# A change to a kernel

A Trainium2 kernel in Tile for eight cores. Each change is traced through the code before it is run; then its result is given, and at the end why.

## The inputs

From the reference program:

~~~python
kernel_name = 'mk_xattn_ffn_d1_seqx_r4_9c85bd'
~~~

The reference program's inputs, by name, type and shape, before any split over the cores:

~~~text
x: bfloat16 [8, 512, 256]
ctx_1024: bfloat16 [8, 512, 256]
L0_xattn_Wq: bfloat16 [256, 256]
L0_xattn_Wkv: bfloat16 [256, 512]
L0_xattn_Wo: bfloat16 [256, 256]
L0_xattn_rel_bias: bfloat16 [32, 16]
L0_ffn_gate_weight: bfloat16 [32, 256]
L0_ffn_e_score_correction_bias: bfloat16 [32]
L0_ffn_experts_gate_up: bfloat16 [32, 256, 256]
L0_ffn_experts_down: bfloat16 [32, 256, 128]
L0_ffn_shared_gate_w: bfloat16 [256, 256]
L0_ffn_shared_up_w: bfloat16 [256, 256]
L0_ffn_shared_down_w: bfloat16 [256, 256]
~~~

## The kernel

This version passes the check below.

~~~python
import numpy as np
import ml_dtypes
from contextlib import ExitStack
from concourse import bass, mybir
from concourse.libnrt import PhysicalAddress, get_dma_mask_from_physical, logical_to_physical_core_id
BF = mybir.dt.bfloat16
F16 = mybir.dt.float16
F32 = mybir.dt.float32
ALU = mybir.AluOpType
ACT = mybir.ActivationFunctionType
AX = mybir.AxisListType
ENG = mybir.EngineType
NH, D, E, NE = 16, 16, 256, 32
NPB = 3
NSP = 2
def input_shard_spec():
    ax = ("core_a", "core_b", "hbm")
    return {"x": (ax, None, None), "ctx_1024": (ax, None, None)}
def _bucket(rel):
    rel = np.asarray(rel)
    b = (rel > 0).astype(np.int64) * 16
    a = np.abs(rel)
    af = np.maximum(a, 1).astype(np.float32)
    large = 8 + (np.log(af / np.float32(8)).astype(np.float32) / np.float32(np.log(16.0)) * np.float32(8)).astype(np.int32)
    large = np.minimum(large, 15)
    return b + np.where(a < 8, a, large)
def _const_bucket():
    c = np.zeros((32, 512), np.float32)
    i = np.arange(511)
    c[_bucket(255 - i), i] = 1.0
    return c.astype(ml_dtypes.bfloat16)
def _const_flip():
    return np.eye(128, dtype=np.float32)[::-1].astype(ml_dtypes.bfloat16)
def _const_ident():
    return np.eye(128, dtype=np.float32).astype(np.float16)
def _const_mask():
    p = np.arange(128)
    return ((p[:, None] % 64) // 16 == np.arange(4)[None]).astype(np.float32)
def _const_sel():
    c = np.zeros((32, 8, 128), np.float32)
    for e in range(8):
        c[e, e] = 1.0
    return c.reshape(32, 1024).astype(ml_dtypes.bfloat16)
def kernel(tc, ins, outs):
    nc = tc.nc
    x_d, ctx_d, out_d = ins["x"], ins["ctx_1024"], outs[0]
    wq_d, wkv_d, wo_d, rb_d = ins["L0_xattn_Wq"], ins["L0_xattn_Wkv"], ins["L0_xattn_Wo"], ins["L0_xattn_rel_bias"]
    gate_d, gb_d = ins["L0_ffn_gate_weight"], ins["L0_ffn_e_score_correction_bias"]
    egu_d, ed_d = ins["L0_ffn_experts_gate_up"], ins["L0_ffn_experts_down"]
    sg_d, su_d, sd_d = ins["L0_ffn_shared_gate_w"], ins["L0_ffn_shared_up_w"], ins["L0_ffn_shared_down_w"]
    cb_d = nc.inline_tensor(_const_bucket(), name="c_bucket")
    cf_d = nc.inline_tensor(_const_flip(), name="c_flip")
    ci_d = nc.inline_tensor(_const_ident(), name="c_ident")
    cs_d = nc.inline_tensor(_const_sel(), name="c_sel")
    cm_d = nc.inline_tensor(_const_mask(), name="c_mask")
    with ExitStack() as st:
        cp = st.enter_context(tc.sbuf_pool(name="cp", bufs=1))
        dp = st.enter_context(tc.tile_pool(name="dp", bufs=1, space=bass.MemoryType.DRAM))
        wk = st.enter_context(tc.sbuf_pool(name="wk", bufs=3))
        psm = st.enter_context(tc.psum_pool(name="psm", bufs=1))
        pso = st.enter_context(tc.psum_pool(name="pso", bufs=2))
        pp = st.enter_context(tc.sbuf_pool(name="pp", bufs=8))
        hp = st.enter_context(tc.sbuf_pool(name="hp", bufs=4))
        zz = cp.tile([128, 512], BF, name="zz")
        nc.vector.memset(zz[:], 0.0)
        xt = cp.tile([128, 4, E], BF, name="xt")
        ctx = cp.tile([128, 4, E], BF, name="ctx")
        xv = x_d[:].rearrange("b (t p) h -> p (b t) h", p=128)
        cb = cp.tile([32, 512], BF, name="cb")
        rb = cp.tile([32, 16], BF, name="rb")
        flip = cp.tile([128, 128], BF, name="flip")
        ident = cp.tile([128, 128], F16, name="ident")
        msk = cp.tile([128, 4], F32, name="msk")
        wkv = cp.tile([128, 2, 512], BF, name="wkv")
        wq = cp.tile([128, 2, 256], BF, name="wq")
        wo = cp.tile([128, 2, 256], BF, name="wo")
        selE = cp.tile([128, 8, 128], BF, name="selE")
        cTs = [cp.tile([128, 256], BF, name=f"cT{h}") for h in range(2)]
        gbB = cp.tile([128, 32], BF, name="gbB")
        bfar = cp.tile([128, 2, 2, 4], BF, name="bfar")
        nc.vector.memset(bfar[:], 0.0)
        efar = cp.tile([128, 2, 16], BF, name="efar")
        onesF = cp.tile([128, 17, 32], BF, name="onesF")
        nc.gpsimd.memset(onesF[:], 0.0)
        va3 = cp.tile([128, 2, 2, 4, 32], F16, name="va3")
        nc.gpsimd.memset(va3[:], 0.0)
        nh = cp.tile([128, 2], F32, name="nh")
        nc.vector.memset(nh[:], -0.5)
        eps = cp.tile([128, 1], F32, name="eps")
        nc.vector.memset(eps[:], 1e-5)
        one1 = cp.tile([128, 128], BF, name="one1")
        nc.vector.memset(one1[:], 1.0)
        nc.vector.memset(selE[:], 0.0)
        for h in range(2):
            nc.vector.memset(cTs[h][:], 0.0)
        onesS = cp.tile([128, 2, 32], BF, name="onesS")
        va = cp.tile([128, 4, 2, 2, 4, 32], F16, name="va")
        for s in range(2):
            nc.vector.memset(onesS[:, s, 16 * s:16 * s + 16], 1.0)
            nc.vector.memset(onesS[:, s, 16 - 16 * s:32 - 16 * s], 0.0)
            nc.vector.memset(va[:, :, :, s, :, 16 - 16 * s:32 - 16 * s], 0.0)
        gT = cp.tile([128, 2, 32], BF, name="gT")
        sgT = cp.tile([128, 2, 256], BF, name="sgT")
        suT = cp.tile([128, 2, 256], BF, name="suT")
        sdT = cp.tile([128, 2, 256], BF, name="sdT")
        wgu = [cp.tile([128, 2, 1024], BF, name=f"wgu{i}") for i in range(8)]
        wd = [cp.tile([128, 1, 1024], BF, name=f"wd{i}") for i in range(8)]
        every = [cp.tile([128, 2, 8, E], BF, name=f"every{h}") for h in range(2)]
        ctxT = cp.tile([128, 2, 512], BF, name="ctxT")
        kr = [cp.tile([128, 512], F16, name=f"kr{c}") for c in range(2)]
        kT = [cp.tile([128, 4, 512], F16, name=f"kT{c}") for c in range(2)]
        qT = [cp.tile([128, 2, 256], F16, name=f"qT{h}") for h in range(2)]
        T = [cp.tile([128, 4, 384], BF, name=f"T{i}") for i in range(4)]
        ew = cp.tile([16, 512], BF, name="ew")
        attnT = [[cp.tile([128, 256], F16, name=f"attnT{h}{c}") for c in range(2)] for h in range(2)]
        xhT = [cp.tile([128, 2, 256], F16, name=f"xhT{h}") for h in range(2)]
        xlT = [cp.tile([128, 2, 256], F16, name=f"xlT{h}") for h in range(2)]
        cB = [cp.tile([128, 32, 256], BF, name=f"cB{h}") for h in range(2)]
        res = [cp.tile([128, 2, E], BF, name=f"res{h}") for h in range(2)]
        rcs = {(h, c): cp.tile([128, 256], F32, name=f"rc{h}{c}") for h in range(2) for c in range(2)}
        def stats(srcs, h):
            mv = wk.tile([128, 2, 2], F32, name="mv")
            s6s = []
            for i, s in enumerate(srcs):
                s6 = wk.tile([128, 6], F32, name="s6")
                nc.vector.bn_stats(s6[:], s)
                s6s.append(s6)
            for i in range(2):
                nc.vector.bn_aggr(mv[:, i, :], s6s[i][:])
            rs = wk.tile([128, 2], F32, name="rs")
            if h == 0:
                nc.scalar.activation(rs[:], mv[:, :, 1], ACT.Ln, bias=eps[:])
                nc.scalar.activation(rs[:], rs[:], ACT.Exp, scale=-0.5)
            else:
                va_ = wk.tile([128, 2], F32, name="va_")
                nc.vector.tensor_scalar(va_[:], mv[:, :, 1], 1e-5, None, ALU.add)
                nc.gpsimd.tensor_tensor(rs[:], va_[:], nh[:], ALU.pow)
            return mv, rs
        ms = tc.manual_schedule(engines={ENG.PE, ENG.Activation, ENG.DVE, ENG.Pool, ENG.SP})
        ms.__enter__()
        nc.sync.dma_start(out=xt[:, 0:2, :], in_=xv[:, 0:2, :])
        nc.scalar.dma_start(out=ctx[:], in_=ctx_d[:].rearrange("b (t p) h -> p (b t) h", p=128))
        nc.gpsimd.dma_start(out=rb[:], in_=rb_d[:])
        nc.sync.dma_start(out=flip[:], in_=cf_d[:])
        nc.scalar.dma_start(out=wkv[:], in_=wkv_d[:].rearrange("(c p) n -> p c n", p=128))
        nc.gpsimd.dma_start(out=cb[:], in_=cb_d[:])
        for side, row in ((0, 15), (1, 31)):
            nc.gpsimd.dma_start(out=efar[:, side, :], in_=rb_d[row:row + 1, :].broadcast_to([128, 16]))
        nc.scalar.preload_act_table_set("natural_log_exp_and_others")
        nc.sync.dma_start(out=ident[:], in_=ci_d[:])
        nc.sync.dma_start(out=wq[:], in_=wq_d[:].rearrange("(c p) n -> p c n", p=128))
        nc.sync.dma_start(out=msk[:], in_=cm_d[:])
        for side, row in ((0, 15), (1, 31)):
            nc.gpsimd.dma_start(out=bfar[0:128:64, side, :, :], in_=rb_d[row:row + 1, :].rearrange("o (c r a) -> (o r) c a", c=2, r=2))
        nc.sync.dma_start(out=xt[:, 2:4, :], in_=xv[:, 2:4, :])
        def mt(shape, dt):
            return psm.tile(shape, dt, name="mt")
        xns = {}
        def xstats(h):
            xs = [xt[:, 2 * h + i, :] for i in range(2)]
            xns[h] = (xs,) + stats(xs, h)
        def xnorm(h):
            xs, mv, rs = xns[h]
            xn = wk.tile([128, 2, E], F16, name="xn", bufs=2)
            for i in range(2):
                nc.vector.tensor_scalar(xn[:, i, :], xs[i], mv[:, i, 0:1], rs[:, i:i + 1], ALU.subtract, ALU.mult)
            xns[h] = xn
        def xtrans(h):
            xn = xns[h]
            xnT = wk.tile([128, 2, 256], F16, name="xnT", bufs=2)
            tp = mt([128, 2, 256], F16)
            for i in range(2):
                for c in range(2):
                    nc.tensor.transpose(tp[:, c, 128 * i:128 * i + 128], xn[:, i, 128 * c:128 * c + 128], ident[:])
            nc.vector.tensor_copy(xnT[:], tp[:])
            xns[h] = xnT
        def qproj(h, kp0=None):
            xnT = xns[h]
            qp = mt([128, 2, 256], F32)
            for c in range(2):
                for cc in range(2):
                    nc.tensor.matmul(qp[:, c, :], wq[:, cc, 128 * c:128 * c + 128], xnT[:, cc, :],
                                     start=(c == 0 and cc == 0), stop=(cc == 1), skip_group_check=True)
            for c in range(2):
                nc.vector.tensor_copy(qT[h][:, c], qp[:, c])
            if h == 0:
                for a in (0, 2):
                    nc.vector.tensor_scalar(kT[0][:, a, 256:512], kp0[:, 256:512], msk[:, a:a + 1], None, ALU.mult)
        def kproj(c, kp):
            for cc in range(2):
                nc.tensor.matmul(kp[:], wkv[:, cc, 128 * c:128 * c + 128], ctxT[:, cc, :], start=(cc == 0), stop=(cc == 1))
        def kmask(c, a):
            nc.gpsimd.tensor_tensor(kT[c][:, a, :], kr[c][:], msk[:, a:a + 1].broadcast_to([128, 512]), ALU.mult)
        def vproj(kb, vp):
            for c in range(2):
                nc.tensor.matmul(vp[:], ctxT[:, c, 128 * kb:128 * kb + 128], wkv[:, c, 256:512], start=(c == 0), stop=(c == 1))
            return vp
        def vevac(kb, vp):
            vv = vp[:].rearrange("p (c m s d) -> p c m s d", c=2, m=4, s=2)
            nc.vector.tensor_copy(va[:, kb, :, 0, :, 0:16], vv[:, :, :, 0, :])
            nc.vector.tensor_copy(va[:, kb, :, 1, :, 16:32], vv[:, :, :, 1, :])
        with tc.psum_pool(name="ps0", bufs=2) as ps0:
            jk = mt([128, 512], F32)
            def warm(n):
                for _ in range(n):
                    nc.tensor.matmul(jk[:], zz[:, 0:128], zz[:], start=True, stop=True, skip_group_check=True)
            warm(7)
            xstats(0)
            rbp = cp.tile([32, 2, 2, 2, 2], BF, name="rbp")
            for c in range(2):
                nc.vector.tensor_copy(rbp[:, c], rb[:, 8 * c:8 * c + 8].rearrange("b (r a s) -> b s a r", r=2, a=2))
            for c in range(2):
                tp = ps0.tile([128, 512], BF, name="tp")
                for t in range(4):
                    nc.tensor.transpose(tp[:, 128 * t:128 * t + 128], ctx[:, t, 128 * c:128 * c + 128], flip[:])
                nc.scalar.copy(ctxT[:, c, :], tp[:])
            xnorm(0)
            nc.scalar.activation(efar[:], efar[:], ACT.Exp)
            wps = ps0.tile([16, 512], F32, name="kp")
            kp0 = psm.tile([128, 512], F32, name="accA")
            xtrans(0)
            nc.tensor.matmul(wps[0:16, :], rbp[:].rearrange("b c s a r -> b (c s a r)"), cb[:], start=True, stop=True)
            nc.scalar.activation(ew[:], wps[0:16, :], ACT.Exp)
            for a in range(4):
                r = ew[a:a + 1, :]
                nc.sync.dma_start(out=T[0][:, a, :], in_=bass.AP(r.tensor, r.offset, [list(r.ap[0]), [1, 128], [1, 384]]))
            wscr = dp.tile([16, 512], BF, name="wscr")
            nc.sync.dma_start(out=wscr[:], in_=ew[:])
            nc.sync.dma_start(out=wo[:], in_=wo_d[:].rearrange("(c p) n -> p c n", p=128))
            nc.sync.dma_start(out=selE[0:32], in_=cs_d[:].rearrange("k (e p) -> k e p", e=8))
            nc.sync.dma_start(out=gbB[:], in_=gb_d[:].unsqueeze(0).broadcast_to([128, 32]))
            base = wscr[:]
            for i in range(1, 4):
                nc.sync.dma_start(out=T[i][:], in_=bass.AP(base.tensor, base.offset + 4 * i * 512, [[1, 128], [512, 4], [1, 384]]))
            nc.sync.dma_start_transpose(out=gT[:], in_=gate_d[:])
            nc.sync.dma_start_transpose(out=sgT[:], in_=sg_d[:])
            nc.sync.dma_start_transpose(out=suT[:], in_=su_d[:])
            nc.sync.dma_start_transpose(out=sdT[:], in_=sd_d[:])
            for i in range(8):
                nc.sync.dma_start_transpose(out=wgu[i][:], in_=egu_d[4 * i:4 * i + 4].rearrange("e i h -> (e i) h"))
                nc.sync.dma_start_transpose(out=wd[i][:], in_=ed_d[4 * i:4 * i + 4].rearrange("e h i -> (e h) i"))
            kproj(0, kp0)
            for a in (0, 2):
                nc.scalar.mul(kT[0][:, a, 0:256], kp0[:, 0:256], msk[:, a:a + 1])
            qproj(0, kp0)
            vps = [vproj(kb, pso.tile([128, 256], F32, name="os")) for kb in range(2)]
            nc.vector.tensor_copy(kr[0][:], kp0[:])
            for kb in range(2):
                vevac(kb, vps[kb])
            kmask(0, 1)
            kmask(0, 3)
        def efv(side, c, s):
            return efar[:, side, 8 * c + s:8 * c + 8:2].unsqueeze(2).broadcast_to([128, 4, 16])
        def prep():
            nc.gpsimd.tensor_copy(onesF[:, 0:16, 16:32], efar[:, 1, :].unsqueeze(2).broadcast_to([128, 16, 16]))
            yield
            kp = mt([128, 512], F32)
            kproj(1, kp)
            nc.vector.tensor_copy(kr[1][:], kp[:])
            yield
            kmask(1, 0)
            kmask(1, 2)
            yield
            vevac(2, vproj(2, mt([128, 256], F32)))
            yield
            vevac(3, vproj(3, mt([128, 256], F32)))
            yield
            for c in range(2):
                for s in range(2):
                    nc.gpsimd.tensor_tensor(va3[:, c, s, :, 16 * s:16 * s + 16], va[:, 3, c, s, :, 16 * s:16 * s + 16],
                                            efv(1, c, s), ALU.mult)
            yield
            xstats(1)
            yield
            yield
            for a in (1, 3):
                nc.vector.tensor_scalar(kT[1][:, a, :], kr[1][:], msk[:, a:a + 1], None, ALU.mult)
                yield
            xnorm(1)
            yield
            yield
            xtrans(1)
            yield
            yield
            qproj(1)
            yield
        acc = {}
        def chain(h):
            def pause(n0, n1):
                for _ in range((n0, n1)[h]):
                    yield
            yield from pause(5, 2)
            if h in acc:
                x2 = acc[h]
            elif h == 0:
                x2t = psm.tile([128, 2, 256], F32, name="accA")
                x2 = [x2t[:, i, :] for i in range(2)]
            else:
                x2 = [pso.tile([128, 256], F32, name="os")[:] for i in range(2)]
            acc[h] = x2
            for i in range(2):
                nc.tensor.matmul(x2[i], ident[:], xt[:, 2 * h + i, :], start=(i == 0 or h == 1), stop=False, skip_group_check=True)
                for c in range(2):
                    nc.tensor.matmul(x2[i], attnT[h][c][:, 128 * i:128 * i + 128], wo[:, c, :], start=False, stop=(c == 1),
                                     skip_group_check=True)
            yield from pause(3, 2)
            mv = wk.tile([128, 2, 2], F32, name="mv")
            s6 = [wk.tile([128, 6], F32, name="s6") for _ in range(2)]
            for i in range(2):
                nc.vector.bn_stats(s6[i][:], x2[i])
            yield
            for i in range(2):
                nc.vector.bn_aggr(mv[:, i, :], s6[i][:])
            yield
            va_ = wk.tile([128, 2], F32, name="va_")
            nc.vector.tensor_scalar(va_[:], mv[:, :, 1], 1e-5, None, ALU.add)
            rs = wk.tile([128, 2], F32, name="rs")
            nc.gpsimd.tensor_tensor(rs[:], va_[:], nh[:], ALU.pow)
            yield from pause(3, 3)
            xf, xh, xl = [], [], []
            for i in range(2):
                hi = wk.tile([128, E], F16, name="xh")
                nc.vector.tensor_scalar(hi[:], x2[i], mv[:, i, 0:1], rs[:, i:i + 1], ALU.subtract, ALU.mult)
                f = wk.tile([128, E], F32, name="xf")
                nc.vector.tensor_scalar(f[:], x2[i], mv[:, i, 0:1], rs[:, i:i + 1], ALU.subtract, ALU.mult)
                lo = wk.tile([128, E], F16, name="xl")
                nc.gpsimd.tensor_tensor(lo[:], f[:], hi[:], ALU.subtract)
                xf.append(f)
                xh.append(hi)
                xl.append(lo)
                yield
            yield from pause(4, 1)
            tp = mt([128, 2, 256], F16)
            for i in range(2):
                for c in range(2):
                    nc.tensor.transpose(tp[:, c, 128 * i:128 * i + 128], xh[i][:, 128 * c:128 * c + 128], ident[:])
            yield from pause(2, 1)
            nc.vector.tensor_copy(xhT[h][:], tp[:])
            yield from pause(3, 2)
            tp = mt([128, 2, 256], F16)
            for i in range(2):
                for c in range(2):
                    nc.tensor.transpose(tp[:, c, 128 * i:128 * i + 128], xl[i][:, 128 * c:128 * c + 128], ident[:])
            yield from pause(2, 1)
            nc.vector.tensor_copy(xlT[h][:], tp[:])
            yield from pause(3, 2)
            lp = mt([128, 2, 32], F32)
            k = 0
            for i in range(2):
                for src in (xhT[h], xlT[h]):
                    for c in range(2):
                        nc.tensor.matmul(lp[:, i, :], src[:, c, 128 * i:128 * i + 128], gT[:, c, :], start=(k == 0), stop=(k == 7),
                                         skip_group_check=True)
                        k += 1
            sc = wk.tile([128, 2, 33], F32, name="sc")
            nc.vector.memset(sc[:, :, 32:33], 1e-20)
            sg = sc[:, :, 0:32]
            if h == 0:
                nc.scalar.activation(sg, lp[:], ACT.Exp, scale=-1.0)
                yield from pause(4, 3)
                nc.vector.tensor_scalar(sg, sg, 1.0, None, ALU.add)
                yield
                nc.vector.reciprocal(sg, sg)
            else:
                nc.scalar.activation(sg, lp[:], ACT.Tanh, scale=0.5)
                yield from pause(4, 3)
                nc.vector.tensor_scalar(sg, sg, 0.5, 0.5, ALU.mult, ALU.add)
            yield
            sfc = wk.tile([128, 2, 32], F32, name="sfc")
            nc.vector.tensor_tensor(sfc[:], sg, gbB[:].unsqueeze(1).broadcast_to([128, 2, 32]), ALU.add)
            yield
            gm = wk.tile([128, 2, 8], F32, name="gm")
            nc.vector.tensor_reduce(gm[:], sfc[:].rearrange("p t (g e) -> p t g e", e=4), AX.X, ALU.max)
            yield
            m8 = wk.tile([128, 2, 8], F32, name="m8")
            gr = wk.tile([128, 2, 8], F32, name="gr")
            for t in range(2):
                nc.vector.max(m8[:, t, :], gm[:, t, :])
            yield
            nc.vector.memset(m8[:, :, 4:8], 3.0e38)
            yield
            for t in range(2):
                nc.vector.match_replace(gr[:, t, :], m8[:, t, :], gm[:, t, :], -3.0e38)
            yield
            nc.vector.tensor_tensor(gr[:], gr[:], gm[:], ALU.not_equal)
            yield
            mk = wk.tile([128, 2, 32], F32, name="mk")
            nc.vector.tensor_tensor(mk[:].rearrange("p t (g e) -> p (t g) e", e=4),
                                    sfc[:].rearrange("p t (g e) -> p (t g) e", e=4),
                                    gr[:].rearrange("p t g -> p (t g)").unsqueeze(2).broadcast_to([128, 16, 4]), ALU.mult)
            yield
            t8 = wk.tile([128, 2, 8], F32, name="t8")
            mr = wk.tile([128, 2, 32], F32, name="mr")
            for t in range(2):
                nc.vector.max(t8[:, t, :], mk[:, t, :])
            yield
            nc.vector.memset(t8[:, :, 6:8], 3.0e38)
            yield
            for t in range(2):
                nc.vector.match_replace(mr[:, t, :], t8[:, t, :], mk[:, t, :], -3.0e38)
            yield
            nc.vector.tensor_tensor(mr[:], mr[:], mk[:], ALU.not_equal)
            yield
            nc.vector.tensor_tensor(sg, sg, mr[:], ALU.mult)
            yield
            dn = wk.tile([128, 2], F32, name="dn")
            nc.vector.tensor_reduce(dn[:], sc[:], AX.X, ALU.add)
            yield
            nc.vector.reciprocal(dn[:], dn[:])
            yield
            cw = wk.tile([128, 2, 32], F16, name="cw")
            nc.vector.scalar_tensor_tensor(cw[:], sg, 2.5, dn[:].unsqueeze(2).broadcast_to([128, 2, 32]), ALU.mult, ALU.mult)
            yield
            yield
            cps = mt([32, 256], F16)
            for t in range(2):
                nc.tensor.transpose(cps[:, 128 * t:128 * t + 128], cw[:, t, :], ident[:])
            cT = cTs[h]
            yield
            nc.vector.tensor_copy(cT[0:32, :], cps[:])
            cd = dp.tile([32, 256], BF, name=f"cscr{h}")
            nc.sync.dma_start(out=cd[:], in_=cT[0:32, :])
            for lo, hi in ((0, 4), (4, 8), (8, 16), (16, 32)):
                nc.sync.dma_start(out=cB[h][:, lo:hi, :],
                                  in_=cd[lo:hi, :].rearrange("e t -> (e t)").unsqueeze(0).broadcast_to([128, 256 * (hi - lo)]))
            yield
        def step(g):
            if g is not None:
                next(g, None)
        pss_cm = tc.psum_pool(name="pss", bufs=2, reuse_waits="tile")
        pss = pss_cm.__enter__()
        pairs = [(h, c, s, kp) for h in range(2) for c in range(2) for s in range(2) for kp in range(2)]
        def scaled(pr):
            return pr > (0, 0, 0, 1)
        carry = []
        def scores(pr, gens, fine, tms, both=False):
            h, c, s, kp = pr
            Ps = []
            new = []
            for a_ in range(2):
                a = s + 2 * a_
                sps = pss.tile([128, 2, 2, 256], F32, name="sps")
                far = []
                for b in range(2):
                    kb = 2 * kp + b
                    for r in range(2):
                        nc.tensor.matmul(sps[:, r, b, :], kT[c][64 * r:64 * r + 64, a, 128 * kb:128 * kb + 128],
                                         qT[h][64 * r:64 * r + 64, c, :], start=(b == 0), stop=False,
                                         tile_position=(64 * r, 0), skip_group_check=True)
                    fq = [q for q in range(2) if abs(kb - (2 * h + q)) >= 2]
                    if len(fq) == 1 or fq and not scaled(pr):
                        far.append((b, 128 * fq[0], 128 * fq[-1] + 128))
                for b, lo, hi in far:
                    for r in range(2):
                        nc.tensor.matmul(sps[:, r, b, lo:hi], one1[64 * r:64 * r + 64, 0:128],
                                         bfar[64 * r:64 * r + 64, kp, c, a:a + 1].broadcast_to([64, hi - lo]),
                                         start=False, stop=False, tile_position=(64 * r, 0), skip_group_check=True)
                P = pp.tile([128, 2, 2, 256], BF, name="P")
                nc.scalar.activation(P[:], sps[:], ACT.Exp)
                new.append((pr, a_, P))
                if carry:
                    pv(*carry.pop(0))
                for g in gens + fine:
                    step(g)
                for tm in (tms[:2] if both and a_ == 0 else tms[a_:a_ + 1] if not both else []):
                    tmult(*tm)
                Ps.append(P)
                if a_ == 1 or pr[0] == 1 and pr[1] == 0:
                    finish_late()
                for g in fine + fine:
                    step(g)
            return Ps, new
        def tmult(pr, a_, P):
            h, c, s, kp = pr
            for b in range(2):
                kb = 2 * kp + b
                nq = [q for q in range(2) if abs(kb - (2 * h + q)) < 2]
                if nq:
                    lo, hi = 128 * nq[0], 128 * nq[-1] + 128
                    j = 256 * h + lo - 128 * (kb - 1)
                    (nc.vector if hi - lo == 256 or (h, c, s) == (0, 0, 0) or (h, c) == (1, 0) else nc.gpsimd).tensor_tensor(
                        P[:, :, b, lo:hi], P[:, :, b, lo:hi], T[2 * c + s][:, 2 * a_:2 * a_ + 2, j:j + hi - lo], ALU.mult)
        os_ = {}
        def pv(pr, Ps, whats=(0, 1)):
            h, c, s, kp = pr
            if (s, kp) == (0, 0) and 0 in whats:
                os_[h, c] = pso.tile([128, 2, 256], F32, name="os")
            o = os_[h, c]
            for what in whats:
                for b in range(2):
                    for m in range(4):
                        kb = 2 * kp + b
                        if what == 0:
                            w = va3[:, c, s, m, :] if (h, kb) == (0, 3) and scaled(pr) else va[:, kb, c, s, m, :]
                        elif kb == 3 - 3 * h and scaled(pr):
                            o0 = 32 * (8 * c + 2 * m + s) + 16 - 16 * s
                            w = onesF[:].rearrange("p k e -> p (k e)")[:, o0:o0 + 32]
                        else:
                            w = onesS[:, s, :]
                        nc.tensor.matmul(o[32 * m:32 * m + 32, what, :], w, Ps[m % 2][:, m // 2, b, :],
                                         start=(what == 0 and (s, kp, b) == (0, 0, 0)), stop=False,
                                         tile_position=(0, 32 * m), skip_group_check=True)
            if 1 in whats and (s, kp) == (1, 1) and (h, c) in ((0, 1), (1, 0)):
                rc = rcs[h, c]
                nc.scalar.activation(rc[:], o[:, 1, :], ACT.Ln)
                nc.scalar.activation(rc[:], rc[:], ACT.Exp, scale=-1.0)
                late.append((h, c))
        late = []
        def finish_late():
            while late:
                h, c = late.pop(0)
                nc.vector.tensor_tensor(attnT[h][c][:], os_[h, c][:, 0, :], rcs[h, c][:], ALU.mult)
        def norm(h, c):
            o = os_[h, c]
            rc = rcs[h, c]
            for k in range(4):
                nc.vector.reciprocal(rc[:, 64 * k:64 * k + 64], o[:, 1, 64 * k:64 * k + 64])
                yield
            nc.vector.tensor_tensor(attnT[h][c][:], o[:, 0, :], rc[:], ALU.mult)
            yield
        genP, genA, genB = prep(), chain(0), chain(1)
        q = []
        gens, fine = [genP], []
        tms = []
        for n, pr in enumerate(pairs):
            if n <= 8 and len(q) > 2:
                it = q.pop(0)
                carry += [it + ((0,),), it + ((1,),)]
            Ps, tms = scores(pr, gens, fine, tms, n == 8)
            q.append((pr, Ps))
            if n >= 8 and len(q) > 2:
                it = q.pop(0)
                pv(*it, whats=(0,) if n != 8 and n != 15 else (0, 1))
                if n != 8 and n != 15:
                    carry.append(it + ((1,),))
            if n == 8:
                pv(*q.pop(0))
                nc.gpsimd.tensor_copy(onesF[:, 0:16, 16:32], efar[:, 0, :].unsqueeze(2).broadcast_to([128, 16, 16]))
                for c in range(2):
                    for s in range(2):
                        v0 = va[:, 0, c, s, :, 16 * s:16 * s + 16]
                        nc.gpsimd.tensor_tensor(v0, v0, efv(0, c, s), ALU.mult)
                for g in gens + fine:
                    for _ in g:
                        pass
                gens, fine = [], [genA]
            if n == 6:
                gens = gens + [norm(0, 0)]
        for tm in tms:
            tmult(*tm)
        pss_cm.__exit__(None, None, None)
        psg = st.enter_context(tc.psum_pool(name="psg", bufs=2, reuse_waits="tile"))
        def gu(h, n, t0=0, nt=256):
            up = psg.tile([128, 2, nt], F32, name="up")
            gp = psg.tile([128, 2, nt], F32, name="gp")
            cb_ = None
            for which, dst in ((1, up), (0, gp)):
                if which == 0 and h == 0 and 2 <= n <= NPB:
                    cb_ = cbc(n)
                for j in range(2):
                    for c in range(2):
                        if n == 0:
                            w = (suT if which else sgT)[:, c, 128 * j:128 * j + 128]
                        else:
                            e = 2 * (n - 1) + j
                            w = wgu[e // 4][:, c, 256 * (e % 4) + 128 * which:256 * (e % 4) + 128 * which + 128]
                        nc.tensor.matmul(dst[:, j, :], w, xhT[h][:, c, t0:t0 + nt], start=(j == 0 and c == 0), stop=(c == 1),
                                         skip_group_check=True)
            return up, gp, cb_
        def cbc(n):
            cb_ = mt([128, 2, 256], F32)
            for j in range(2):
                nc.tensor.matmul(cb_[:, j, :], selE[:, 2 * (n - 1) + j, :], cTs[0][:], start=(j == 0), stop=True, skip_group_check=True)
            return cb_
        def gact(h, n, up, gp, cb_, slot=None, t0=0, nt=256):
            sg = hp.tile([128, 2, nt], BF, name="sg")
            if cb_ is not None:
                cs = hp.tile([128, 2, nt], BF, name="cs")
                nc.scalar.copy(cs[:], cb_[:])
            nc.scalar.activation(sg[:], gp[:], ACT.Silu)
            hh = hp.tile([128, 2, nt], BF, name="hh")
            if n == 0:
                nc.vector.tensor_tensor(hh[:], sg[:], up[:], ALU.mult)
            else:
                uc = hp.tile([128, 2, nt], BF, name="uc")
                cs = cs[:] if cb_ is not None else cB[h][:, 2 * (n - 1):2 * n, t0:t0 + nt]
                nc.vector.tensor_tensor(uc[:], up[:], cs, ALU.mult)
                step(slot)
                nc.vector.tensor_tensor(hh[:], sg[:], uc[:], ALU.mult)
            return hh
        def down(h, n, hh, ts=(0, 1)):
            ws = [sdT[:, j, :] if n == 0 else
                  wd[(2 * (n - 1) + j) // 4][:, 0, 256 * ((2 * (n - 1) + j) % 4):256 * ((2 * (n - 1) + j) % 4) + 256] for j in range(2)]
            jt = [(j, t) for j in range(2) for t in ts] if n < 16 else [(j, t) for t in ts for j in range(2)]
            for j, t in jt:
                nc.tensor.matmul(acc[h][t], hh[:, j, 128 * (t - ts[0]):128 * (t - ts[0]) + 128], ws[j],
                                 start=False, stop=(n == 16 and j == 1), skip_group_check=True)
            if n == 16:
                for t in ts:
                    if t == 0 or h == 1:
                        nc.scalar.copy(res[h][:, t, :], acc[h][t])
                    else:
                        nc.vector.tensor_copy(res[h][:, t, :], acc[h][t])
        def chainB():
            yield from norm(1, 1)
            yield from chain(1)
        oki = cp.tile([1, 1], mybir.dt.int32, name="oki")
        okf = cp.tile([128, 16], BF, name="okf")
        okr = cp.tile([128, 8, 16], BF, name="okr")
        nc.gpsimd.memset(okr[:], 0.0)
        def check():
            okc = wk.tile([128, 5], F32, name="okc")
            nc.gpsimd.memset(okc[:], 1.0)
            rbm = wk.tile([32, 16], F32, name="rbm")
            nc.gpsimd.tensor_scalar(rbm[:], rb[:], -6.0, 6.0, ALU.max, ALU.min)
            nc.vector.tensor_tensor(rbm[:], rbm[:], rb[:], ALU.is_equal)
            nc.vector.tensor_reduce(okc[0:32, 4:5], rbm[:], AX.X, ALU.min)
            cls = []
            for k in rcs:
                cl = pp.tile([128, 512], F32, name="P")[:, 0:256]
                nc.gpsimd.tensor_scalar(cl, rcs[k][:], 1e-30, 1e10, ALU.max, ALU.min)
                cls.append(cl)
            yield
            for k, cl in zip(rcs, cls):
                nc.vector.tensor_tensor(cl, cl, rcs[k][:], ALU.is_equal)
                yield
            for k, cl in enumerate(cls):
                nc.vector.tensor_reduce(okc[:, k:k + 1], cl, AX.X, ALU.min)
                yield
            okm = wk.tile([128, 1], F32, name="okm")
            nc.vector.tensor_reduce(okm[:], okc[:], AX.X, ALU.min)
            nc.vector.tensor_copy(okf[:], okm[:].broadcast_to([128, 16]))
            yield
        def count():
            cnt = mt([1, 8], F32)
            nc.tensor.matmul(cnt[:], one1[:, 0:1], okr[:, :, 0], start=True, stop=True)
            okn = wk.tile([1, 1], F32, name="okn")
            nc.vector.tensor_reduce(okn[:], cnt[:], AX.X, ALU.min)
            nc.vector.tensor_copy(oki[:], okn[:])
        def safe_attention():
            vevac(0, vproj(0, mt([128, 256], F32)))
            rp = mt([16, 512], F32)
            nc.tensor.matmul(rp[:], rb[:], cb[:], start=True, stop=True)
            wt = pp.tile([16, 1024], BF, name="P")
            nc.vector.tensor_copy(wt[:, 256:767], rp[:, 0:511])
            nc.vector.tensor_copy(wt[:, 0:256], wt[:, 256:257].broadcast_to([16, 256]))
            nc.vector.tensor_copy(wt[:, 767:1024], wt[:, 766:767].broadcast_to([16, 257]))
            ws2 = dp.tile([16, 1024], BF, name="ws2")
            nc.sync.dma_start(out=ws2[:], in_=wt[:])
            b2 = ws2[:]
            for hd in range(NH):
                c, r, a = hd // 8, hd % 8 // 4, hd % 4
                m, s = hd % 8 // 2, hd % 2
                Bt = T[hd % 4][:].rearrange("p a b -> p (a b)")
                nc.sync.dma_start(out=Bt[:, 0:896], in_=bass.AP(b2.tensor, b2.offset + 1024 * hd, [[1, 128], [1, 896]]))
                for qb in range(4):
                    h, q2 = qb // 2, qb % 2
                    sp = psg.tile([128, 512], F32, name="up")
                    nc.tensor.matmul(sp[:], qT[h][64 * r:64 * r + 64, c, 128 * q2:128 * q2 + 128], kT[c][64 * r:64 * r + 64, a, :],
                                     start=True, stop=True, tile_position=(64 * r, 0))
                    sb = pp.tile([128, 512], F32, name="P")
                    for kb in range(4):
                        u = 128 * (qb - kb + 3)
                        nc.vector.tensor_tensor(sb[:, 128 * kb:128 * kb + 128], sp[:, 128 * kb:128 * kb + 128], Bt[:, u:u + 128], ALU.add)
                    mx = wk.tile([128, 1], F32, name="mx")
                    nc.vector.tensor_reduce(mx[:], sb[:], AX.X, ALU.max)
                    nc.vector.tensor_scalar(mx[:], mx[:], -1.0, None, ALU.mult)
                    P = hp.tile([128, 512], F16, name="sg")
                    sm = wk.tile([128, 1], F32, name="sm")
                    nc.scalar.activation(P[:], sb[:], ACT.Exp, bias=mx[:], accum_out=sm[:])
                    nc.vector.reciprocal(sm[:], sm[:])
                    pt = psg.tile([128, 512], F16, name="gp")
                    for kb in range(4):
                        nc.tensor.transpose(pt[:, 128 * kb:128 * kb + 128], P[:, 128 * kb:128 * kb + 128], ident[:])
                    PT = hp.tile([128, 512], F16, name="uc")
                    nc.vector.tensor_copy(PT[:], pt[:])
                    o = mt([128, 16], F32)
                    for kb in range(4):
                        nc.tensor.matmul(o[:], PT[:, 128 * kb:128 * kb + 128], va[:, kb, c, s, m, 16 * s:16 * s + 16],
                                         start=(kb == 0), stop=(kb == 3))
                    nc.vector.tensor_scalar(kr[h][:, 256 * q2 + 16 * hd:256 * q2 + 16 * hd + 16], o[:], sm[:], None, ALU.mult)
            for qb in range(4):
                h, q2 = qb // 2, qb % 2
                for c in range(2):
                    tp = mt([128, 128], F16)
                    nc.tensor.transpose(tp[:], kr[h][:, 256 * q2 + 128 * c:256 * q2 + 128 * c + 128], ident[:])
                    nc.vector.tensor_copy(attnT[h][c][:, 128 * q2:128 * q2 + 128], tp[:])
        out_v = out_d[:].rearrange("r (t p) h -> p r t h", p=128)
        def collect(h):
            ev = every[h]
            sh = [ev[:]] + [okr[:]]
            with tc.collective(replica_groups=[list(range(8))], shared_outs=sh, sems=3) as cc:
                cc.remote_dma_broadcast_einops(okr[:], okf[:], remote_sem=cc.sems[2], repeat="R p f -> S p R f")
                for arm in tc.SwitchCoreId([ENG.Pool], n=512):
                    r = arm.logical % 8
                    if r != 0:
                        me = arm.pa.phys
                        dst = logical_to_physical_core_id(arm.logical - r, arm.node_id_4, trn_type="TRN2")
                        pa = PhysicalAddress.from_phys(dst)
                        mask = get_dma_mask_from_physical(me, dst)
                        m8_ = sum(1 << k for k in [k for k in range(16) if mask >> k & 1][:8])
                        for t in range(2):
                            cc.remote_dma(ev[:, t, r, :], res[h][:, t, :], remote_sem=cc.sems[t], pid=pa.pnc, routing_id=pa.rid,
                                          dma_engine_mask=m8_)
                    else:
                        cc.wait_entry_barrier(synchronizes=[ev[:]])
                        for t in range(2):
                            cc.wait_inc(cc.sems[t], 7 * 8, acquire=[ev[:, t]])
                cc.wait_inc(cc.sems[2], 16, acquire=[okr[:]])
            for t in range(2):
                nc.sync.dma_start(out=out_v[:, 1:8, 2 * h + t], in_=ev[:, t, 1:8, :])
                if t == 0:
                    nc.sync.dma_start(out=out_v[:, 0, 2 * h:2 * h + 2], in_=res[h][:])
        def redo():
            safe_attention()
            for h in range(2):
                for _ in chain(h):
                    pass
            for h in range(2):
                for n in range(17):
                    up, gp, cb_ = gu(h, n)
                    down(h, n, gact(h, n, up, gp, cbc(1) if (h, n) == (0, 1) else cb_))
                collect(h)
        genB = chainB()
        genC = check()
        prev = None
        for h in range(2):
            for n in range(17 if h == 0 else 17 - NSP):
                ug = ug1[:2] + (cbc(1),) if (h, n) == (0, 1) else gu(h, n)
                if (h, n) == (0, 0):
                    for i in q:
                        pv(*i)
                    ug1 = gu(0, 1)
                    for g in fine[::-1]:
                        for _ in g:
                            pass
                hh = gact(h, n, *ug, slot=genB if h == 0 else genC)
                if prev is not None:
                    down(*prev)
                if h == 0:
                    step(genB)
                    step(genB)
                else:
                    step(genC)
                if h == 0 and 8 <= n < 16:
                    k = n - 8
                    nc.gpsimd.memset(every[k // 4][:, (k % 4) // 2, 4 * (k % 2):4 * (k % 2) + 4], 0.0)
                prev = (h, n, hh)
                if (h, n) == (1, 11):
                    for _ in genC:
                        pass
                    collect(0)
                if (h, n) == (1, 14):
                    count()
            if h == 0:
                for _ in genB:
                    pass
        for t in range(2):
            for n in range(17 - NSP, 17):
                hh = gact(1, n, *gu(1, n, 128 * t, 128), t0=128 * t, nt=128)
                down(*prev)
                prev = (1, n, hh, (t,))
        down(*prev)
        collect(1)
        okv = nc.values_load(oki[0:1, 0:1], min_val=0, max_val=128, skip_runtime_bounds_check_because="a count of 128 partitions")
        with tc.If(okv < 128, preferred_fallthrough_block=False):
            redo()
        ms.__exit__(None, None, None)
~~~

## The check

Each version is built for the chip and then run in the instruction-level simulator with its race detector on. The run must end, and the outputs must be finite and agree with the reference within bounds. A version can fail by a data race, a semaphore race, a deadlock, NaN or inf, wrong values, a read of memory that it has not written, or a refusal by the build. The simulator fills memory that was never written with NaN and refuses most reads of bytes that still belong to an earlier tile. Tile gives a tile its slot at its first write; tiles of one tag take their slots in the order in which the code first writes them, while other ready work may be reordered; a deadlock over slots is found when the kernel is built. The race detector takes semaphore waits and drains, with what follows from them, as order. Queue order serves between TensorE's matmuls and transposes, except in the row-tile case below; on another engine it does not order a compute instruction's write after an earlier compute instruction's read, whatever the distance. It also counts as data races, when nothing orders them, two engines on one PSUM bank and 32-partition quadrant, reads included; two matmuls from different row tiles of one tiling mode into one bank and quadrant; and two Pool instructions in which different Q7 cores both read or both write the same 16 partitions, the cores being counted from each operand's start partition. A wait on an engine's compute instruction covers its earlier compute instructions. Most reads of SBUF or PSUM bytes last written under another tensor's name are refused, padding included.

## Change 1, to the kernel above

~~~diff
--- before.py
+++ after.py
@@ -165,22 +165,28 @@
             for i in range(2):
                 nc.vector.tensor_scalar(xn[:, i, :], xs[i], mv[:, i, 0:1], rs[:, i:i + 1], ALU.subtract, ALU.mult)
             xns[h] = xn
-        def xtrans(h):
+        def xtrans_pe(h):
             xn = xns[h]
-            xnT = wk.tile([128, 2, 256], F16, name="xnT", bufs=2)
             tp = mt([128, 2, 256], F16)
             for i in range(2):
                 for c in range(2):
                     nc.tensor.transpose(tp[:, c, 128 * i:128 * i + 128], xn[:, i, 128 * c:128 * c + 128], ident[:])
+            return tp
+        def xtrans(h):
+            xnT = wk.tile([128, 2, 256], F16, name="xnT", bufs=2)
+            tp = xtrans_pe(h)
             nc.vector.tensor_copy(xnT[:], tp[:])
             xns[h] = xnT
-        def qproj(h, kp0=None):
+        def qproj_pe(h):
             xnT = xns[h]
             qp = mt([128, 2, 256], F32)
             for c in range(2):
                 for cc in range(2):
                     nc.tensor.matmul(qp[:, c, :], wq[:, cc, 128 * c:128 * c + 128], xnT[:, cc, :],
                                      start=(c == 0 and cc == 0), stop=(cc == 1), skip_group_check=True)
+            return qp
+        def qproj(h, kp0):
+            qp = qproj_pe(h)
             for c in range(2):
                 nc.vector.tensor_copy(qT[h][:, c], qp[:, c])
             if h == 0:
@@ -278,11 +284,16 @@
                 yield
             xnorm(1)
             yield
-            yield
-            xtrans(1)
-            yield
-            yield
-            qproj(1)
+            xnT = wk.tile([128, 2, 256], F16, name="xnT", bufs=2)
+            tp = xtrans_pe(1)
+            yield
+            nc.vector.tensor_copy(xnT[:], tp[:])
+            yield
+            xns[1] = xnT
+            qp = qproj_pe(1)
+            yield
+            for c in range(2):
+                nc.vector.tensor_copy(qT[1][:, c], qp[:, c])
             yield
         acc = {}
         def chain(h):
@@ -523,12 +534,14 @@
         gens, fine = [genP], []
         tms = []
         for n, pr in enumerate(pairs):
-            if n <= 8 and len(q) > 2:
+            if n <= 7 and len(q) > 2 or n == 8:
                 it = q.pop(0)
                 carry += [it + ((0,),), it + ((1,),)]
             Ps, tms = scores(pr, gens, fine, tms, n == 8)
             q.append((pr, Ps))
-            if n >= 8 and len(q) > 2:
+            if n == 7:
+                pv(*q.pop(0))
+            if n > 8 and len(q) > 2:
                 it = q.pop(0)
                 pv(*it, whats=(0,) if n != 8 and n != 15 else (0, 1))
                 if n != 8 and n != 15:
~~~

### Trace

1. The hunks, in order.
 - `xtrans` is split: `xtrans_pe(h)` allocates the `mt` tile (pool `psm`, one slot) and issues four transposes. `xtrans` allocates `xnT`, calls it and copies.
 - `qproj` is split the same way: `qproj_pe(h)` allocates `qp` from `mt` and issues four matmuls. `qproj(h, kp0)` loses its default argument.
 - `prep()` opens the two calls for h=1 and puts yields between the PE part and the DVE copy. It touches `xnT`, `tp`, `qp`, `qT[1]`, `xns[1]`.
 - The pair loop changes its pop conditions. This affects the order of `pv`, the lists `carry` and `q`, and the release of `P` tiles and `os_` tiles.

2. Names and arguments. `xtrans(0)` still reads `xns[0]`, which `xnorm(0)` set to the F16 `xn`. `xtrans_pe` reads it before `xns[h] = xnT` replaces it. `qproj(0, kp0)` passes the now mandatory argument, and the only call without it was `qproj(1)`, which is removed. The last lines of `qproj`, after `if h == 0`, still mask `kp0[:, 256:512]` for a = 0 and 2. For half 0 the instruction stream is unchanged, since `xnT`'s `tile()` call issues nothing by itself.

3. Half 1 in `prep`. The order is `xnorm(1)` (sets `xns[1]` to `xn`), yield, `tp = xtrans_pe(1)` (reads `xn`), yield, copy `tp` to `xnT`, yield, `xns[1] = xnT`, `qp = qproj_pe(1)`, yield, two copies into `qT[1]`. Does `qproj_pe` see the transposed tile? Yes, `xns[1] = xnT` stands directly before it. Shapes: `tp` is [128,2,256] F16 (1 KiB per partition), `qp` is [128,2,256] F32 = 2048 bytes, exactly one PSUM bank. The first matmul of `qp` has `start` at c=0, cc=0 only; c=1 lands on disjoint columns whose bits that start cleared. By the Trainium skill's PSUM page a start clears the bits of the whole bank on the quadrants written, so c=1, cc=0 overwrites and cc=1 adds.

4. Does some step need `qT[1]` earlier than it now arrives? Count the `next` calls. `fine` is empty and `gens` holds `genP`, so each pair steps it twice, once per `a_`.
 Steps 1 to 6: onesF, kproj(1), kmask, V block 2, V block 3, va3. Step 7: `xstats(1)`; step 8: empty; steps 9 and 10: kT[1] for a = 1 and 3; step 11: `xnorm(1)`.
 Old: 12 empty, 13 xtrans, 14 empty, 15 qproj. New: 12 transposes, 13 copy, 14 matmuls, 15 copies to `qT[1]`.
 Step 15 is n=7, a_=0. The first reader of `qT[h=1]` is `scores` of pair 8, n=8. The write is traced before it. The kT[1] masks at steps 9 and 10 fall at n=4, read for s=1 from n=6; those are untouched.

5. Does holding the sole `mt` slot across a yield block anything? `tp` is live from step 12 (n=5, a_=1) to step 13 (n=6, a_=0), `qp` from step 14 (n=6, a_=1) to step 15 (n=7, a_=0). Between them the code issues scores (`pss`), exp, `pv` (`pso`) and `tmult`, which use no `mt`. `genA` enters `fine` only after n=8. So no second `mt` tile is first written while `tp` or `qp` waits for its reader. At step 14 `qp` needs the slot of `tp`, whose only reader, the copy of step 13, is earlier. The PE wait on that DVE copy has no return edge: the copy waits for the transposes and stands behind earlier DVE work, all of it written before the matmuls of `qp`. No cycle.

6. `xnT` has `bufs=2` and two tiles in all, so the half 1 copy takes a fresh slot. Engines: DVE reads PSUM and writes SBUF; F16 transposes write the input dtype with even 128-column runs, so each pair of 2-byte elements fills an aligned word. These operands are those of the old calls.

7. The pair loop, by hand; indices are those of `pairs`.
 n=0,1,2: q grows to [0,1,2]. n=3: pops 0 into `carry`, q becomes [1,2,3]. n=4, 5, 6: pop 1, 2, 3.
 n=7: q is [4,5,6]; 4 goes to `carry`; `scores` pops both halves, one per a_; append gives [5,6,7]; then the new line runs `pv` on 5, leaving [6,7].
 n=8: `or n == 8` pops 6 into `carry`; `scores` consumes both halves; q is [7,8]. `n > 8` is false. The `if n == 8` block runs `pv` on 7; q is [8].
 The old loop at n=8 carried 5, then ran 6 and 7 and left [8]. The state after n=8 is equal, so n=9 onward is the same: n=9 gives [8,9], n=10 pops 8. No pair is skipped or repeated, and order 4, 5, 6, 7 holds.

8. Is each P multiplied by T before its `pv`? `tms` of pair n runs inside `scores(n+1)`. Pair 5: in scores(6), before `pv(5)` after scores(7). Pair 6: in scores(7), before scores(8), where it is consumed. Pair 7: `both` is true at n=8, so both multiplies run at a_=0, before `pv(7)`. All precede.

9. Could `carry` be non-empty when `pv(5)` is called directly, so order in the accumulator changes? At n=7 two entries were added and two popped, so it is empty. `pv(5)` with default `whats` writes what 0 then 1; `start` is true only for (s,kp,b)=(0,0,0) with what 0, which belongs to pair 4, earlier. `os_[0, 1]` exists since pair 4's what 0.

10. Tables overwritten at n=8. The Pool writes to `onesF` and to `va[:, 0]` follow `pv(7)` in the code, and `pv(6)` ran inside scores(8), earlier still. Pairs 5 and 7 read `va3` at kb=3, written in step 6 (n=2). `late` for (0,1) is still appended by `pv(7)`; `finish_late` runs later as before.

11. P slots: eight buffers, two per pair. scores(8) takes the slots of pair 4, whose `pv` was issued during scores(7). scores(9) needs pair 5's, consumed at n=7, sooner than before. `pso`: `os_[1, 0]` is first written at n=10 in the slot of `os_[0, 0]`, whose reader `norm(0, 0)` is drained at n=8. No wait points forward.

12. Bank conflicts: the DVE read of `tp` or `qp` concerns the `mt` bank, into which PE writes nothing until the next `mt` tile, which waits for the release. `pv(5)` writes `os_[0, 1]` while `norm(0, 0)` reads `os_[0, 0]`, separate tiles of separate banks. The `pv` column tiles are on distinct quadrants; row tiles of the score matmuls write `sps[:, r]`, 2 KiB each, separate banks, unchanged.

13. Weighing. No fault was found; the change moves independent work and keeps the accumulation sequence. The riskiest new access is `pv(5)` straight after scores(7), closed by `tmult` of pair 5 having run in scores(6) and by `carry` being empty; next is `qT[1]`, closed by step 15 at n=7. The forecast is a pass.

Verdict before the run: it passes the check (chance of passing: 94 in 100).

### Result

The version passed the check.

## Why change 1 passed

A near version read memory that it had not written, or went out of bounds:

~~~text
concourse.bass_interp.WorkerFailure: Worker process crashed during simulation: 1 (exit code 1), 2 (exit code 1), 3 (exit code 1), 4 (exit code 1), 5 (exit code 1), 6 (exit code 1), 7 (exit code 1), 8 (exit code 1)
Worker 1 raised RuntimeError: Attempt to read data for sbuf tensor qT1_182 (id: 58) accessed memory that's uninitialized
(The other workers' errors are in this exception's `raised`, and on stderr.)
~~~

From that version to this one:

~~~diff
--- before.py
+++ after.py
@@ -285,14 +285,11 @@
             xnorm(1)
             yield
-            yield
             xnT = wk.tile([128, 2, 256], F16, name="xnT", bufs=2)
             tp = xtrans_pe(1)
             yield
-            yield
             nc.vector.tensor_copy(xnT[:], tp[:])
             yield
             xns[1] = xnT
             qp = qproj_pe(1)
-            yield
             yield
             for c in range(2):
~~~

The easiest place to break is the arrival of `qT[1]`. The code decides it: `scores` steps each generator in `gens` once per `a_`, and `fine` is empty until n=8 ends. `prep()` therefore gets two steps per pair and sixteen before pair 8, the first with h=1. Its matmuls read `qT[h]` at the top of `scores`, before that pair's own step.

In the passing version `xnorm(1)` is step 11, the transposes 12, the copy to `xnT` 13, `qproj_pe(1)` 14, and `nc.vector.tensor_copy(qT[1][:, c], qp[:, c])` 15. Step 15 is n=7, `a_`=0, so the write is issued one step before the last one that would serve.

The near version has three more `yield` lines: after `xnorm(1)`, `xtrans_pe(1)` and `qproj_pe(1)`. Its transposes are step 13, the copy 15, the matmuls 16, and the copies to `qT[1]` 18, which is n=8, `a_`=1. The matmuls of n=8, `a_`=0 then read a `qT1` nobody has written; the message names that tensor, uninitialized.

The reordered pops hold too: after n=8, `q` is [8] as before, with pairs 4, 5, 6, 7 accumulated in order.

On a chip. No chip run of this version is shown, and a pass in the simulator leaves that open.

The trace in hindsight. The forecast was right. Step 4 decided it: it counted `prep()` steps and put the `qT[1]` copies at step 15, n=7, ahead of the n=8 reader, the very margin that the near version lost. Steps 7 to 9 closed the other change with a recountable state of `q` and `carry`. The pass settles, for the simulator, the doubts of steps 5, 11 and 12 over the `mt` slot, the `P` slots and the banks. No step rested on left-out lines.

To carry over. When work is spread over yields of a generator that the consumer's loop steps, count the steps up to the producing write and compare that with the steps made before the first reader, including whether the reader comes before the step in its own iteration.
